# Interleaving large and small experts in the graded expert loop, with finer half sizes, 16-row moves and swapped add targets

A Trainium2 kernel in raw Bass, reviewed for correctness before it was run.

## The reference

~~~python
import numpy as np
import jax
import jax.numpy as jnp
def _softmax(x, axis=-1):
    return jax.nn.softmax(x, axis=axis)
def _gelu(x):
    return jax.nn.gelu(x, approximate=True)
def _silu(x):
    return jax.nn.silu(x)
def _sigmoid(x):
    return jax.nn.sigmoid(x)
def _layernorm(x, axis=-1, eps=1e-05):
    m = jnp.mean(x, axis=axis, keepdims=True)
    v = jnp.var(x, axis=axis, keepdims=True)
    return (x - m) / jnp.sqrt(v + eps)
def _scatter_add(tgt, idx, src, axis=0):
    return tgt.at[idx].add(src)
def _segment_sum(src, seg, n):
    return jax.ops.segment_sum(src, seg, n)
kernel_name = 'mk_seq_preln_d1_jaxref_r8_daf3a8'
def setup_inputs(seed: int=0):
    np.random.seed(seed)
    _w = jnp.asarray
    def _L0_attn_setup():
        import jax, jax.numpy as jnp
        import numpy as np
        D_MODEL = 256
        N_HEADS = 16
        HEAD_DIM = D_MODEL // N_HEADS
        WINDOW = 32
        G = 16
        LN_EPS = 1e-05
        def _sparse_mask(T, dtype=jnp.float32):
            i = jnp.arange(T)[:, None]
            j = jnp.arange(T)[None, :]
            band = (j <= i) & (j >= i - WINDOW + 1)
            neg = jnp.array(-jnp.inf, dtype)
            mask = jnp.full((G + T, G + T), neg, dtype)
            mask = mask.at[:G, :].set(0.0)
            mask = mask.at[:, :G].set(0.0)
            mask = mask.at[G:, G:].set(jnp.where(band, jnp.array(0.0, dtype), neg))
            return mask
        key = jax.random.key(seed)
        ks = jax.random.split(key, 6)
        B, T, D = (2, 256, D_MODEL)
        s = 1.0 / np.sqrt(D)
        return {'x': jax.random.normal(ks[0], (B, T, D), jnp.float32), 'global_tokens': jax.random.normal(ks[1], (1, G, D), jnp.float32) * 0.02, 'ln_scale': jnp.ones((D,), jnp.float32), 'ln_bias': jnp.zeros((D,), jnp.float32), 'Wq': jax.random.normal(ks[2], (D, D), jnp.float32) * s, 'Wk': jax.random.normal(ks[3], (D, D), jnp.float32) * s, 'Wv': jax.random.normal(ks[4], (D, D), jnp.float32) * s, 'Wo': jax.random.normal(ks[5], (D, D), jnp.float32) * s}
    _L0_attn_in = _L0_attn_setup()
    def _L0_ffn_setup():
        import jax, jax.numpy as jnp
        import numpy as np
        TOP_K = 6
        CAP_FACTOR = 2
        def _shared_swiglu(x, wg, wu, wd):
            return jax.nn.silu(x @ wg.T) * (x @ wu.T) @ wd.T
        key = jax.random.key(seed)
        ks = jax.random.split(key, 8)
        B, S, D, E, F, FS = (4, 256, 256, 64, 176, 352)
        scale = jnp.float32(0.02)
        return {'hidden_states': jax.random.normal(ks[0], (B, S, D), jnp.float32), 'gate_w': jax.random.normal(ks[1], (E, D), jnp.float32) * scale, 'w_gate': jax.random.normal(ks[2], (E, F, D), jnp.float32) * scale, 'w_up': jax.random.normal(ks[3], (E, F, D), jnp.float32) * scale, 'w_down': jax.random.normal(ks[4], (E, D, F), jnp.float32) * scale, 'sh_gate': jax.random.normal(ks[5], (FS, D), jnp.float32) * scale, 'sh_up': jax.random.normal(ks[6], (FS, D), jnp.float32) * scale, 'sh_down': jax.random.normal(ks[7], (D, FS), jnp.float32) * scale}
    _L0_ffn_in = _L0_ffn_setup()
    _d = {'L0_attn_x': _L0_attn_in['x'], 'L0_attn_global_tokens': _L0_attn_in['global_tokens'], 'L0_attn_ln_scale': _L0_attn_in['ln_scale'], 'L0_attn_ln_bias': _L0_attn_in['ln_bias'], 'L0_attn_Wq': _L0_attn_in['Wq'], 'L0_attn_Wk': _L0_attn_in['Wk'], 'L0_attn_Wv': _L0_attn_in['Wv'], 'L0_attn_Wo': _L0_attn_in['Wo'], 'L0_ffn_gate_w': _L0_ffn_in['gate_w'], 'L0_ffn_w_gate': _L0_ffn_in['w_gate'], 'L0_ffn_w_up': _L0_ffn_in['w_up'], 'L0_ffn_w_down': _L0_ffn_in['w_down'], 'L0_ffn_sh_gate': _L0_ffn_in['sh_gate'], 'L0_ffn_sh_up': _L0_ffn_in['sh_up'], 'L0_ffn_sh_down': _L0_ffn_in['sh_down']}
    _x0 = _d['L0_attn_x']
    _d['L0_attn_x'] = jax.random.normal(jax.random.fold_in(jax.random.key(seed), 1), (1, 2048, 256), dtype=_x0.dtype)
    del _x0
    return _d
def reference(L0_attn_x, L0_attn_global_tokens, L0_attn_ln_scale, L0_attn_ln_bias, L0_attn_Wq, L0_attn_Wk, L0_attn_Wv, L0_attn_Wo, L0_ffn_gate_w, L0_ffn_w_gate, L0_ffn_w_up, L0_ffn_w_down, L0_ffn_sh_gate, L0_ffn_sh_up, L0_ffn_sh_down):
    def _L0_attn_ref(x, global_tokens, ln_scale, ln_bias, Wq, Wk, Wv, Wo):
        import jax, jax.numpy as jnp
        import numpy as np
        D_MODEL = 256
        N_HEADS = 16
        HEAD_DIM = D_MODEL // N_HEADS
        WINDOW = 32
        G = 16
        LN_EPS = 1e-05
        def _sparse_mask(T, dtype=jnp.float32):
            i = jnp.arange(T)[:, None]
            j = jnp.arange(T)[None, :]
            band = (j <= i) & (j >= i - WINDOW + 1)
            neg = jnp.array(-jnp.inf, dtype)
            mask = jnp.full((G + T, G + T), neg, dtype)
            mask = mask.at[:G, :].set(0.0)
            mask = mask.at[:, :G].set(0.0)
            mask = mask.at[G:, G:].set(jnp.where(band, jnp.array(0.0, dtype), neg))
            return mask
        B, T, D = x.shape
        residual = x
        mu = jnp.mean(x, axis=-1, keepdims=True)
        var = jnp.mean(jnp.square(x - mu), axis=-1, keepdims=True)
        xn = (x - mu) * jax.lax.rsqrt(var + LN_EPS) * ln_scale + ln_bias
        g = jnp.broadcast_to(global_tokens, (B, G, D))
        xg = jnp.concatenate([g, xn], axis=1)
        def proj(W):
            return (xg @ W.T).reshape(B, G + T, N_HEADS, HEAD_DIM)
        Q, K, V = (proj(Wq), proj(Wk), proj(Wv))
        scale = HEAD_DIM ** (-0.5)
        scores = jnp.einsum('bqhd,bkhd->bhqk', Q, K) * scale
        scores = scores + _sparse_mask(T, scores.dtype)[None, None]
        attn = jax.nn.softmax(scores, axis=-1)
        out = jnp.einsum('bhqk,bkhd->bqhd', attn, V).reshape(B, G + T, D)
        out = out[:, G:] @ Wo.T
        return out + residual
    def _L0_ffn_ref(hidden_states, gate_w, w_gate, w_up, w_down, sh_gate, sh_up, sh_down):
        import jax, jax.numpy as jnp
        import numpy as np
        TOP_K = 6
        CAP_FACTOR = 2
        def _shared_swiglu(x, wg, wu, wd):
            return jax.nn.silu(x @ wg.T) * (x @ wu.T) @ wd.T
        B, S, D = hidden_states.shape
        E = gate_w.shape[0]
        x = hidden_states.reshape(-1, D)
        N = x.shape[0]
        A = N * TOP_K
        C = CAP_FACTOR * ((A + E - 1) // E)
        scores = jax.nn.softmax(x @ gate_w.T, axis=-1)
        topk_w, topk_idx = jax.lax.top_k(scores, TOP_K)
        topk_w = topk_w / (topk_w.sum(-1, keepdims=True) + 1e-20)
        flat_e = topk_idx.reshape(-1)
        flat_w = topk_w.reshape(-1)
        order = jnp.argsort(flat_e)
        se = flat_e[order]
        st = order // TOP_K
        sw = flat_w[order]
        counts = jnp.bincount(flat_e, length=E)
        offsets = jnp.cumsum(counts) - counts
        pos = jnp.arange(A) - offsets[se]
        valid = pos < C
        pos_c = jnp.minimum(pos, C - 1)
        buf = jnp.zeros((E, C, D), x.dtype).at[se, pos_c].add(jnp.where(valid[:, None], x[st], jnp.zeros((), x.dtype)))
        g = jnp.einsum('ecd,efd->ecf', buf, w_gate)
        u = jnp.einsum('ecd,efd->ecf', buf, w_up)
        eo = jnp.einsum('ecf,edf->ecd', jax.nn.silu(g) * u, w_down)
        gathered = eo[se, pos_c] * (sw * valid.astype(sw.dtype))[:, None]
        y = jnp.zeros_like(x).at[st].add(gathered).reshape(B, S, D)
        return y + _shared_swiglu(hidden_states, sh_gate, sh_up, sh_down)
    x = L0_attn_x
    x = x + _L0_attn_ref(_layernorm(x, axis=-1), L0_attn_global_tokens, L0_attn_ln_scale, L0_attn_ln_bias, L0_attn_Wq, L0_attn_Wk, L0_attn_Wv, L0_attn_Wo)
    x = x + _L0_ffn_ref(_layernorm(x, axis=-1), L0_ffn_gate_w, L0_ffn_w_gate, L0_ffn_w_up, L0_ffn_w_down, L0_ffn_sh_gate, L0_ffn_sh_up, L0_ffn_sh_down)
    return x
_drawn_inputs = setup_inputs
def setup_inputs(seed=0):
    import zlib
    import numpy as np
    out = dict(_drawn_inputs(seed))
    spreads = {'L0_attn_ln_scale': (1.0, 0.2), 'L0_attn_ln_bias': (0.0, 0.1)}
    factors = {'L0_attn_global_tokens': 26.376,
     'L0_ffn_gate_w': 8.0,
     'L0_ffn_w_gate': 8.0,
     'L0_ffn_w_up': 8.0,
     'L0_ffn_w_down': 8.0,
     'L0_ffn_sh_gate': 5.791,
     'L0_ffn_sh_up': 5.729,
     'L0_ffn_sh_down': 5.73}
    for name, (base, spread) in spreads.items():
        noise = np.random.default_rng([zlib.crc32(name.encode()), seed]).standard_normal(out[name].shape)
        drawn = base * np.exp(spread * noise) if base else spread * noise
        out[name] = jnp.asarray(drawn.astype(out[name].dtype))
    for name, factor in factors.items():
        out[name] = (out[name] * factor).astype(out[name].dtype)
    return out
~~~

## The kernel before

This version passed the check below.

Parts that the change does not touch are left out, as marked.

~~~python
from contextlib import ExitStack
import concourse.bass as bass
from concourse import mybir
F32 = mybir.dt.float32
BF16 = mybir.dt.bfloat16
I32 = mybir.dt.int32
U32 = mybir.dt.uint32
ALU = mybir.AluOpType
ACT = mybir.ActivationFunctionType
AX = mybir.AxisListType
P = 128
T, D = 2048, 256
NT = T // P
DC = D // P
H, HD, G, WIN = 16, 16, 16, 32
BLK = 64
NB = P // BLK
WK = WIN + BLK
NK = WK + G
RG = 4
NJ = H // RG
HV = HD + 1
EX, TOPK, F, FS = 64, 6, 176, 352
CAP = 2 * ((T * TOPK + EX - 1) // EX)
MAIN = 256
TPE = CAP // P
FT = F - P
W1C = 2 * P + 64 + FT
META = D
ROW = 272
ZW = 2176
ZN = EX * P * ROW // (P * ZW)
LN_EPS = 1e-5
SM_SCALE = float(HD) ** -0.5
NEG = -1e30
BIG = 1 << 15
UN = 4
FC = 3
NL = 2
NTL = 4
NPAIR = (NT - NL - NTL) // 2
NTP = NTL // 2
NQ = NT // 4
WARM = (10, 3, 2)
PIECES = ((0, 1), (1, 3), (4, 4), (8, 4), (12, 4))
NORMED = (0, 1, NQ, 2 * NQ)
BY_DVE = range(2, 6)
FSP = FC * P
AHEAD = 12
LEVELS = ((4, 128), (4, 120), (8, 112), (12, 104), (12, 96), (8, 88), (4, 80))
HALF = [P] * AHEAD + [h for n, h in LEVELS for _ in range(n)]
KEY = 1 << 18
WSLOT = 2 * W1C + 2 * D
class Step:
    def __init__(self, off, i=None, coef=0):
        self.off, self.i, self.coef = off, i, coef
    def __add__(self, n):
        return Step(self.off + n, self.i, self.coef)
    def __sub__(self, n):
        return self + -n
    def times(self, per, n=0):
        const = per * self.off + n
        return const if self.i is None else self.i * (per * self.coef) + const
    def turn(self, per, n=0, ring=UN):
        const = per * (self.off // ring) + n
        return const if self.i is None else self.i * (per * self.coef // ring) + const
    @property
    def slot(self):
        return self.off % UN
    @property
    def odd(self):
        return self.off % 2
    def first(self, n=1):
        return self.i is None and self.off < n
def build(nc, x, glob, ln_s, ln_b, wq, wk, wv, wo, gate, w1, w2, shg, shu, shd, out):
    rows = nc.dram_tensor("expert_rows", (EX * CAP, ROW), F32, kind="Internal").ap()
    acc_b = nc.dram_tensor("acc_b", (T, D), F32, kind="Internal").ap()
    with ExitStack() as ctx:
        def sb(name, shape, dt=F32):
            return ctx.enter_context(nc.sbuf_tensor(name, shape, dt))
        def sem(name):
            return ctx.enter_context(nc.semaphore(name))
        def sem2(name, n=2):
            return [sem(f"{name}{j}") for j in range(n)]
        PS = ctx.enter_context(nc.psum_tensor("PS", [P, 8, 512], F32))
# ... lines 86 to 94 left out
        parity = sb("parity", [P, 2])
        iota_e = sb("iota_e", [P, EX])
        token1 = sb("token1", [P, NT])
        lns = sb("lns", [P, 2, DC])
# ... lines 99 to 104 left out
        XN = sb("XN", [P, 2, D])
# ... lines 106 to 121 left out
        QT = sb("QT", [P, 2, DC, NB, 2, BLK])
        KW = sb("KW", [P, 2, DC, NB, NK])
        VS = sb("VS", [P, UN, H, HV])
        VW = sb("VW", [P, UN, NB, H, HV])
        SMX = sb("SMX", [P, NT * D])
        SM = SMX[:, 0:2 * H * NK].rearrange("p (t h k) -> p t h k", t=2, h=H)
        XA = SMX[:, 0:NTL * D].rearrange("p (t d) -> p t d", t=NTL)
        smax = sb("smax", [P, 2, H])
        PT = sb("PT", [P, RG, NJ, P])
        rden = sb("rden", [P, H])
        AO = sb("AO", [P, 2, D])
        AOT = sb("AOT", [P, 2, DC, P])
        X1 = sb("X1", [P, NT, D])
        XR = sb("XR", [P, UN, ROW])
# ... lines 136 to 139 left out
        etop = sb("etop", [P, TOPK])
        esum = sb("esum", [P, 1])
        wsum = sb("wsum", [P, 1])
        winv = sb("winv", [P, 1])
        top = sb("top", [P, 8])
        topi = sb("topi", [P, 8], U32)
        hot = sb("hot", [P, 2, TOPK, EX], BF16)
        half = sb("half", [P, TOPK // 2, EX], BF16)
        hotp = sb("hotp", [P, TOPK, EX])
        M = sb("M", [P, 2, EX], BF16)
        Macc = sb("Macc", [P, EX], BF16)
        place = sb("place", [P, TOPK])
        over = sb("over", [P, TOPK])
        slotf = sb("slotf", [P, TOPK])
        slot = sb("slot", [P, UN, TOPK], I32)
        expert_col = sb("expert_col", [EX, P])
        tie = sb("tie", [EX, EX])
        room = sb("room", [1, EX])
        count_e = sb("count_e", [EX, 1])
        diag = sb("diag", [EX, EX])
        key_row = sb("key_row", [EX, EX])
        key_col = sb("key_col", [EX, 1])
        above = sb("above", [EX, EX])
        rank = sb("rank", [EX, 1])
        at_rank = sb("at_rank", [EX, EX])
        by_rank = sb("by_rank", [P, EX])
        ids = sb("ids", [1, EX], I32)
        excess = sb("excess", [1, EX])
        most = sb("most", [1, 1])
        spill = sb("spill", [1, 1])
        crowded = sb("crowded", [1, 1], I32)
        TH = sb("TH", [P, FC, P])
        SG1 = sb("SG1", [P, FC, P])
        SH = sb("SH", [P, FC, P])
        TH2 = sb("TH2", [P, FC, 2 * P])
        SG2 = sb("SG2", [P, FC, 2 * P])
        SH2 = sb("SH2", [P, FC, 2 * P])
        W1 = sb("W1", [P, UN, DC, W1C])
        W2 = sb("W2", [P, UN, 2, D])
        XG = sb("XG", [P, UN, 2, ROW])
        XET = sb("XET", [P, 2, DC, MAIN])
# ... lines 181 to 184 left out
        SL = sb("SL", [P, 2, 2, MAIN])
        HE = sb("HE", [P, 2, 2, MAIN])
        YE = sb("YE", [P, UN, 2, D])
        zero = sb("zero", [P, ZW])
        XB = sb("XB", [P, NT, D])
# ... lines 190 to 235 left out
        cnt_done, order_const = sem("cnt_done"), sem("order_const")
        rank_ready, order_done, order_ready = sem("rank_ready"), sem("order_done"), sem("order_ready")
        routed = sem("routed")
        g_done, u_done = sem("g_done"), sem("u_done")
# ... lines 240 to 242 left out
        sh_mul, shd_done, sh_add = sem("sh_mul"), sem("shd_done"), sem("sh_add")
        b_ready, out_filled = sem("b_ready"), sem("out_filled")
        ew_loaded = sem2("ew_loaded", AHEAD)
        w2_doubled = sem("w2_doubled")
# ... lines 247 to 277 left out
        LB, LP, LC, LD, LE, LF = 1, 2, 3, 4, 5, 6
# ... lines 279 to 293 left out
        def pair_home(p):
            return (SG2, 6) if p in (NPAIR - 1, NPAIR + 1) else (SH2, 7)
        def vw_all(b):
            return 48 * (b // UN + 1) - (16 if b % UN == 0 else 0)
        def in_flight(engine, step, even):
            if not even:
# ... lines 300 to 303 left out
                step(Step(p))
            with engine.Fori(0, EX // AHEAD - 2) as i:
                for j in range(AHEAD):
                    step(Step(AHEAD + j, i, AHEAD))
            for p in range(AHEAD * (EX // AHEAD - 1), EX):
                step(Step(p))
        def rest_in_flight(engine, step):
            with engine.Fori(0, EX // AHEAD) as i:
                for j in range(AHEAD):
                    step(Step(EX + j, i, AHEAD))
            for p in range(EX + EX // AHEAD * AHEAD, 2 * EX):
                step(Step(p))
        def has(e, end):
            return e.i is not None or 0 <= e.off < end
        def even_half(e):
            return P
        def graded_half(e):
            return HALF[e.off]
        def home(e):
            return e.off % AHEAD
        def adds_before(e, nt):
            return e.turn(32) if nt == 2 else e.turn(16, 16 * EX // UN)
        def sums_before(e, nt):
            return e.times(2) if nt == 2 else e.times(1, EX)
        def tokens(v, b, n):
            return v[b * P:(b + n) * P, :].rearrange("(t p) d -> p t d", p=P)
        TAIL = (4, 7)
        NE = 3
        ctx.enter_context(nc.allow_low_precision(reason="whole numbers up to 16"))
        block = ctx.enter_context(nc.Block())
        def zero_piece(engine, t, k):
            dst = rows.rearrange("(e t p) r -> t e (p r)", t=TPE, p=P)[t].rearrange("e (h w) -> e h w", h=2)
            return engine.dma_start(dst[:, :, k * ZW:(k + 1) * ZW], zero[:, :])
        @block.sync
        def _(sp):
            def piece(q):
                t, n = PIECES[q]
# ... lines 341 to 343 left out
            sp.dma_start(lns[:, 0, :], ln_s).then_inc(ln_loaded, 16)
            sp.dma_start(lns[:, 1, :], ln_b).then_inc(ln_loaded, 16)
            for q in range(1, len(PIECES)):
                piece(q)
            chunk = "(c p) n -> p c n"
            for dst, src in ((wo_s, wo), (gate_s, gate)):
                sp.dma_start(dst[:, :, :], src.rearrange(chunk, p=P)).then_inc(wog_loaded, 16)
            sp.dma_start(shg_s[:, :, 0:FS], shg.rearrange(chunk, p=P)).then_inc(sh_loaded, 16)
            sp.dma_start(shu_s[:, :, 0:FS], shu.rearrange(chunk, p=P)).then_inc(sh_loaded, 16)
            sp.dma_start(shd_s[:, 0:2, :], shd[0:2 * P, :].rearrange(chunk, p=P)).then_inc(sh_loaded, 16)
            sp.dma_start(shd_s[0:FS - 2 * P, 2, :], shd[2 * P:FS, :]).then_inc(sh_loaded, 16)
            def weights(e, j):
                sp.dma_start(W1S[j], w1[bass.ds(e, 1)].rearrange("e p c n -> p (e c) n")).then_inc(ew_loaded[j], 16)
                sp.dma_start(W2S[j][:, 0, :], w2[bass.ds(e, 1), 0:P].rearrange("e p n -> p (e n)")).then_inc(ew_loaded[j], 16)
                sp.dma_start(W2S[j][0:FT, 1, :], w2[bass.ds(e, 1), P:F].rearrange("e p n -> p (e n)"))\
                  .then_inc(ew_loaded[j], 16)
            slots = rows.rearrange("(e s) r -> e s r", e=EX)
            def expert_rows(e, j, first, nt, half=P):
                h = (half + 15) // 16 * 16
                sp.dma_start(XG[0:h, j, 0:nt, :],
                             slots[bass.ds(e, 1), first:first + nt * h, :].rearrange("e (p t) r -> p (e t) r", t=nt))\
                  .then_inc(xg_loaded[j], 16)
            def expert(p):
                return sp.value_load(ids[0:1, bass.ds(p, 1)], min_val=0, max_val=EX - 1)
            def step(s):
                a = s
                if live(a):
                    sp.wait_ge(v_evac, a + 1)
                    if a >= UN:
                        sp.wait_ge(pv_done, RG * (a - UN + 1))
                    v = a % UN
                    sp.dma_start(VW[WIN:WK, v, 0], VS[0:BLK, a % UN]).then_inc(vw_loaded[v], 16)
                    sp.dma_start(VW[0:WK, v, 1], VS[BLK - WIN:P, a % UN]).then_inc(vw_loaded[v], 16)
                    if a > 0:
                        sp.dma_start(VW[0:WIN, v, 0], VS[P - WIN:P, (a - 1) % UN]).then_inc(vw_loaded[v], 16)
                if s == LF + 2:
                    for j in range(UN):
# ... lines 381 to 426 left out
            with sp.Else():
                for p in range(EX - UN):
                    sp.wait_ge(et_done, p + 1)
                    sp.wait_ge(idx_ready, p + 1)
                    n = p + UN
                    expert_rows(n if n < AHEAD else expert(n), n % UN, 0, 2, HALF[n])
                    if p + AHEAD < EX:
                        sp.wait_ge(dn_done, p + 1)
                        weights(expert(p + AHEAD), p % AHEAD)
            sp.wait_ge(adds_closed, 1)
            sp.dma_start(XA[:, :, :], tokens(out, NT - NTL, NTL)).then_inc(rest_loaded, 16)
            sp.dma_start(XB[:, 0:NTL, :], tokens(acc_b, NT - NTL, NTL)).then_inc(rest_loaded, 16)
            for k in range(NTP):
                b = NT - NTL + 2 * k
# ... lines 441 to 444 left out
        def _(pe):
            def warm(n):
                for _ in range(n):
                    pe.matmul(PS[0:WK, 5, 0:P], ident[:, 0:WK], ident[:, :], start=True, stop=True)
            pe.wait_ge(ident_ready, 1)
            warm(WARM[0])
# ... lines 451 to 462 left out
            def queries_keys(a, e1):
                if a > 0:
                    pe.wait_ge(qk_evac, a)
                else:
                    pe.wait_ge(wq_loaded, 16)
                pe.wait_ge(xt_evac, a + 1)
# ... lines 469 to 476 left out
            def step(s):
                a, b1, b2, c, d1, d2, e1, e2 = (s - k for k in (0, LB, LP, LC, LD, LE, LE, LF))
                if live(b1):
                    pe.wait_ge(qk_evac, b1 + 1)
                    if b1 == 0:
                        pe.wait_ge(glob_evac, 1)
                    else:
                        pe.wait_ge(s_read, RG * b1)
                    if b1 > 1:
                        pe.wait_ge(pt_evac, RG * (b1 - 1))
                    for half in range(2):
                        for k in range(DC):
                            for w in range(NB):
                                for g in (2 * half, 2 * half + 1):
                                    r = slice(32 * g, 32 * g + 32)
                                    mm = pe.matmul(S_ps[:, g, NB * k + w, :],
                                                   QT[r, b1 % 2, k, w].rearrange("p e q -> p (e q)"),
                                                   KW[r, b1 % 2, k, w, :], start=True, stop=True)
                        mm.then_inc(s_done, 1)
                if live(d1):
# ... lines 497 to 505 left out
                if live(a):
                    if a in BY_DVE:
                        pe.wait_ge(xn_by_dve, a - BY_DVE.start + 1)
                    else:
                        pe.wait_ge(xn_ready, a + 1 - (len(BY_DVE) if a >= BY_DVE.stop else 0))
                    if c >= 0:
                        pe.wait_ge(ao_ready, c + 1)
                    if a == 0:
                        pe.wait_ge(ident_ready, 1)
                    else:
                        pe.wait_ge(xt_evac, a)
                    for k in range(DC):
                        mm = pe.transpose(XT_ps[:, k, :], XN[:, a % 2, k * P:(k + 1) * P], ident[:, :])
                    mm.then_inc(xt_done, 1)
                    if a == 0:
                        global_keys()
                    elif a < LP:
                        warm(WARM[1])
                    if a < LP:
# ... lines 525 to 586 left out
                if live(d2):
# ... lines 588 to 590 left out
                    pe.matmul(pos_ps, tri[:, :], M[:, d2 % 2, :], start=True, stop=False)
                    pe.matmul(pos_ps, ones[:, :], Macc[:, :], start=False, stop=True).then_inc(pos_done, 1)
                if live(b2):
                    transposes(2)
# ... lines 595 to 662 left out
            B = NT - 1
            def placed(d2):
# ... lines 665 to 668 left out
                pe.matmul(last_pos_ps, tri[:, :], M[:, d2 % 2, :], start=True, stop=False)
                pe.matmul(last_pos_ps, ones[:, :], Macc[:, :], start=False, stop=True).then_inc(pos_done, 1)
            def rows_turned(d1):
                pe.wait_ge(x2_ready, d1 + 1)
# ... lines 673 to 744 left out
            for p in range(3, NPAIR):
                if p == 3:
                    pe.wait_ge(macc_ready, NT)
                    pe.wait_ge(gexp_ready, NT)
                    pe.wait_ge(topi_ready, NT)
                    pe.matmul(cnt_ps, ones[:, :], Macc[:, :], start=True, stop=True).then_inc(cnt_done, 1)
                if p == 4:
                    pe.wait_ge(rank_ready, 1)
                    pe.wait_ge(x2t_evac, NT)
                    pe.matmul(order_ps, expert_col[:, :], at_rank[:, :], start=True, stop=True)
                    pe.matmul(sorted_ps, count_e[:, :], at_rank[:, :], start=True, stop=True).then_inc(order_done, 1)
                pair_gate(p)
                pair_up(p, pair_halves())
# ... lines 758 to 760 left out
            full = pe.value_load(crowded[0:1, 0:1], min_val=0, max_val=T)
            def experts(nt, end, half):
                def rows_t(e):
                    h = half(e)
# ... lines 765 to 772 left out
                def hidden(e):
# ... lines 774 to 786 left out
                    mm.then_inc(gt_done, 1)
                def down(e):
                    j, q, h = home(e), e.odd, half(e)
                    pe.wait_ge(h_ready, e.times(2, 2))
# ... lines 791 to 835 left out
        def _(act):
# ... lines 837 to 955 left out
            B = NT - 1
# ... lines 957 to 991 left out
            full = act.value_load(crowded[0:1, 0:1], min_val=0, max_val=T)
            def experts(nt, end, half):
                def silus(e):
                    q, n = e.odd, nt * half(e)
# ... lines 996 to 1043 left out
        def _(dve):
# ... lines 1045 to 1051 left out
            class Chain:
                def __init__(self, sem, s, per, base=0):
                    self.sem, self.s, self.per, self.n, self.base = sem, s, per, 0, base
                def __call__(self, ins, held=False):
# ... lines 1056 to 1098 left out
            def residual(c):
# ... lines 1100 to 1108 left out
                link(dve.bn_aggr(mv3[:, :], stats3[:, :]))
                dve.tensor_scalar(veps[:, :], mv3[:, 1:2], LN_EPS, None, ALU.add).then_inc(var_ready, 1)
            def weights(d2):
                wts = XR[:, d2 % UN, META + TOPK:META + 2 * TOPK]
# ... lines 1113 to 1115 left out
                link(dve.reciprocal(winv[:, :], wsum[:, :]))
                dve.tensor_scalar(wts, etop[:, :], winv[:, 0:1], None, ALU.mult).then_inc(wts_ready, 1)
            def marks(d2, ps=pos_ps):
                dve.wait_ge(pos_done, d2 + 1)
                signal(dve.tensor_tensor(hotp[:, :, :], hot[:, d2 % 2],
                                         ps.unsqueeze(1).broadcast_to([P, TOPK, EX]), ALU.mult), pos_read, d2 + 1)
            def choice(d1):
# ... lines 1123 to 1125 left out
                link(dve.max(top[:, :], gate_ps))
                dve.tensor_scalar(gmax[:, :], top[:, 0:1], -1.0, None, ALU.mult).then_inc(gmax_ready, 1)
                signal(dve.max_index(topi[:, :], top[:, :], gate_ps), topi_ready, d1 + 1)
            def slots(d2):
                link(dve.tensor_reduce(place[:, :], hotp[:, :, :], AX.X, ALU.add))
                link(dve.tensor_scalar(over[:, :], place[:, :], float(CAP - 1), float(BIG), ALU.is_gt, ALU.mult))
                link(dve.scalar_tensor_tensor(out=slotf[:, :], in0=XR[:, d2 % UN, META:META + TOPK], scalar=float(CAP),
                                              in1=place[:, :], op0=ALU.mult, op1=ALU.add))
                if d2 >= UN:
                    dve.wait_ge(slot_stored[d2 % UN], 96 * (d2 // UN))
                signal(dve.tensor_tensor(slot[:, d2 % UN, :], slotf[:, :], over[:, :], ALU.add), slot_ready, d2 + 1)
            def lists(d1):
# ... lines 1138 to 1141 left out
                n = TOPK // 2
                link(dve.tensor_tensor(hot[:, d1 % 2], iota_e[:, :].unsqueeze(1).broadcast_to([P, TOPK, EX]),
                                       idx.unsqueeze(2).broadcast_to([P, TOPK, EX]), ALU.is_equal))
                link(dve.tensor_tensor(half[:, :, :], hot[:, d1 % 2, 0:n, :], hot[:, d1 % 2, n:2 * n, :], ALU.add))
                link(dve.tensor_tensor(half[:, 0, :], half[:, 0, :], half[:, 1, :], ALU.add))
                signal(dve.tensor_tensor(M[:, d1 % 2, :], half[:, 0, :], half[:, 2, :], ALU.add), m_ready, d1 + 1)
            def rows(c):
                dve.wait_ge(var_ready, c + 1)
# ... lines 1150 to 1161 left out
            def step(s):
                b1, b2, c, d1, d2, e1, e2 = (s - k for k in (LB, LP, LC, LD, LE, LE, LF))
                if live(b1):
                    if b1 == 0:
                        dve.wait_ge(mask_ready, 1)
                        mk = mask[:, :, :].unsqueeze(1).broadcast_to([P, DC, NB, NK])
                    else:
                        mk = mask[:, 1, :].unsqueeze(1).broadcast_to([P, NJ, NK])
                    for g in range(RG):
# ... lines 1171 to 1184 left out
                if live(b1):
                    for k in range(2):
# ... lines 1187 to 1189 left out
                        h = slice(8 * k, 8 * k + 8)
                        dve.tensor_reduce(smax[:, b1 % 2, h], SM[:, b1 % 2, h, :], AX.X, ALU.max, negate=True)\
                           .then_inc(max_ready, 1)
                if live(b1) and b1 + 2 in BY_DVE:
# ... lines 1194 to 1258 left out
            B = NT - 1
# ... lines 1260 to 1284 left out
            weights(B)
            marks(B, last_pos_ps)
            slots(B)
            pair_product(2)
            pair_hidden(2)
            pair_add(1)
            def ranks():
                eye = ident[0:EX, 0:EX]
                dve.wait_ge(cnt_done, 1)
                dve.wait_ge(order_const, 1)
                link(dve.tensor_tensor(diag[:, :], cnt_ps[0:EX, :], eye, ALU.mult))
                link(dve.tensor_reduce(count_e[:, :], diag[:, :], AX.X, ALU.add))
                link(dve.scalar_tensor_tensor(out=key_row[:, :], in0=cnt_ps[0:EX, :], scalar=float(EX), in1=tie[:, :],
                                              op0=ALU.mult, op1=ALU.add))
                link(dve.tensor_tensor(diag[:, :], key_row[:, :], eye, ALU.mult))
                link(dve.tensor_reduce(key_col[:, :], diag[:, :], AX.X, ALU.add))
                link(dve.tensor_scalar(above[:, :], key_row[:, :], key_col[:, 0:1], None, ALU.is_gt))
                link(dve.tensor_reduce(rank[:, :], above[:, :], AX.X, ALU.add))
                dve.tensor_scalar(at_rank[:, :], iota_e[0:EX, :], rank[:, 0:1], None, ALU.is_equal).then_inc(rank_ready, 1)
            def order():
                dve.wait_ge(order_done, 1)
                link(dve.tensor_tensor(excess[:, :], sorted_ps, room[:, :], ALU.subtract))
                link(dve.tensor_reduce(most[:, :], excess[:, :], AX.X, ALU.max))
                link(dve.tensor_scalar(spill[:, :], most[:, :], 0.0, None, ALU.max))
                link(dve.tensor_copy(crowded[:, :], spill[:, :]))
                link(dve.tensor_copy(ids[:, :], order_ps[0:1, :]))
                dve.tensor_copy(by_rank[:, :], order_ps).then_inc(order_ready, 1)
            for p in range(3, NPAIR):
                if p == 3:
                    ranks()
                if p == 4:
                    order()
                pair_product(p)
                pair_hidden(p)
                if p < NPAIR - 1:
                    pair_add(p - 1)
            dve.wait_ge(order_ready, 1)
            full = dve.value_load(crowded[0:1, 0:1], min_val=0, max_val=T)
            def experts(nt, end, half):
                def choices(e):
                    h = half(e)
                    j = e.slot
                    link = Chain(dve_e, e, NE)
                    dve.wait_ge(xg_loaded[j], e.turn(16, 16))
                    if not e.first(UN):
                        dve.wait_ge(y_stored[j], adds_before(e, nt))
                    idx, wts = (XG[0:h, j, 0:nt, META + k * TOPK:META + (k + 1) * TOPK] for k in range(2))
                    token = XG[0:h, j, 0:nt, META + 2 * TOPK]
                    hh = hit[0:h, 0:nt, :]
                    which = e if nt == 2 else e - EX
                    link(dve.scalar_tensor_tensor(out=hh, in0=idx, scalar=by_rank[0:h, bass.ds(which.times(1), 1)], in1=wts,
                                                  op0=ALU.is_equal, op1=ALU.mult))
                    link(dve.tensor_reduce(wsel[0:h, j, 0:nt], hh, AX.X, ALU.add))
                    link(dve.tensor_scalar(lost[0:h, 0:nt], token, 0.0, float(BIG), ALU.is_equal, ALU.mult))
                    dve.scalar_tensor_tensor(out=dest[0:h, j, 0:nt], in0=lost[0:h, 0:nt], scalar=-1.0, in1=token,
                                             op0=ALU.add, op1=ALU.add).then_inc(idx_ready, 1)
                    link.end()
                def rows_t(e):
                    n = nt * half(e)
                    dve.wait_ge(et_done, e.times(1, 1))
                    if not e.first(2):
                        dve.wait_ge(gt_done, e.times(1, -1))
                    dve.tensor_copy(XET[:, e.odd, :, 0:n],
                                    PS[:, e.odd, :].rearrange("p (c n) -> p c n", c=DC)[:, :, 0:n]).then_inc(et_evac, 1)
                def product(e):
                    q, n = e.odd, nt * half(e)
                    dve.wait_ge(silu_ready, e.times(2, 1))
                    if not e.first(2):
# ... lines 1353 to 1355 left out
                def tail_products(e):
                    q, h = e.odd, half(e)
                    dve.wait_ge(silu_ready, e.times(2, 2))
                    for t in range(nt):
# ... lines 1360 to 1363 left out
                def step(e):
# ... lines 1365 to 1368 left out
                    if has(e + 1, end):
                        tail_products(e + 1)
                        choices(e + 1)
                first = Step(0 if nt == 2 else EX)
                rows_t(first)
                rows_t(first + 1)
# ... lines 1375 to 1380 left out
                if nt == 1:
                    rest_in_flight(dve, step)
                else:
                    in_flight(dve, step, half is even_half)
            with dve.If(full > 0):
                experts(2, EX, even_half)
# ... lines 1387 to 1399 left out
            dve.wait_ge(rest_loaded, 32)
            dve.wait_ge(out_filled, 16 * 3)
            signal(dve.tensor_tensor(X1[:, NT - NTL:NT, :], XA[:, :, :], XB[:, 0:NTL, :], ALU.add), rest_summed, 1)
            pair_add(NPAIR)
            pair_add(NPAIR + 1)
        @block.gpsimd
        def _(pool):
# ... lines 1407 to 1412 left out
            link(pool.memset(ident[:, :], 0.0))
            pool.affine_select(out=ident[:, :], in_=ident[:, :], compare_op=ALU.not_equal, fill=1.0, base=0,
                               pattern=[[-1, P]], channel_multiplier=1).then_inc(ident_ready, 1)
            pool.iota(iota_e[:, :], pattern=[[1, EX]], base=0, channel_multiplier=0, allow_small_or_imprecise_dtypes=True)
            pool.iota(token1[:, :], pattern=[[P, NT]], base=1, channel_multiplier=1,
                      allow_small_or_imprecise_dtypes=True).then_inc(init_done, 1)
            def norms(first, n):
                r = slice(first, first + n)
                mean, var, p = mv1[:, r, 0], mv1[:, r, 1], power[:, 0:n]
                pool.wait_ge(var1_ready, first + n)
                link(pool.tensor_scalar(vt1[:, r], var, 1.0 + LN_EPS, LN_EPS * LN_EPS, ALU.mult, ALU.add))
                pool.tensor_scalar(neg1[:, r], mean, -1.0, None, ALU.mult)
                link(pool.tensor_tensor(scale1[:, r], vt1[:, r], p, ALU.pow))
                pool.tensor_tensor(shift1[:, r], neg1[:, r], scale1[:, r], ALU.mult).then_inc(norm_ready, 1)
            def residual_norms(first, n):
                r = slice(first, first + n)
                var, p = mv1[:, r, 1], power[:, 0:n]
                link(pool.tensor_scalar(rt2[:, r], var, LN_EPS, None, ALU.add))
                link(pool.tensor_tensor(rt1[:, r], rt2[:, r], p, ALU.pow))
                pool.tensor_tensor(res_shift[:, r], neg1[:, r], rt1[:, r], ALU.mult)
                pool.tensor_scalar(res_scale[:, r], rt1[:, r], 1.0, None, ALU.add).then_inc(res_ready, 1)
            norms(0, 1)
            pool.memset(tri[:, :], 1.0)
            link(pool.memset(mask[:, :, :], 0.0))
            for e in range(2):
                mk = mask[e * BLK:(e + 1) * BLK, :, 0:WK]
                link(pool.affine_select(out=mk, in_=mk, compare_op=ALU.is_gt, fill=NEG, base=0,
                                        pattern=[[0, NB], [1, WK]], channel_multiplier=-1))
                link(pool.affine_select(out=mk, in_=mk, compare_op=ALU.is_ge, fill=NEG, base=WIN,
                                        pattern=[[0, NB], [-1, WK]], channel_multiplier=1))
            pool.memset(mask[:, 0, 0:WIN], NEG).then_inc(mask_ready, 1)
            norms(1, NQ - 1)
            link(pool.affine_select(out=tri[:, :], in_=tri[:, :], compare_op=ALU.is_gt, fill=0.0, base=0,
                                    pattern=[[1, P]], channel_multiplier=-1))
            pool.wait_ge(zero_ready, 1)
            pool.wait_ge(wq_loaded, 16)
            pool.wait_ge(wog_loaded, 16 * 2)
            for k in range(ZN):
                zero_piece(pool, 0, k).then_inc(tile_zeroed[0], 16)
            norms(NQ, NQ)
            norms(2 * NQ, 2 * NQ)
            residual_norms(0, NQ)
            residual_norms(NQ, NT - NQ)
            for k in range(ZN):
                zero_piece(pool, 1, k).then_inc(tile_zeroed[1], 16)
            def order_constants():
                pool.iota(expert_col[:, :], pattern=[[0, P]], base=0, channel_multiplier=1, allow_small_or_imprecise_dtypes=True)
                link(pool.iota(tie[:, 0:AHEAD], pattern=[[-1, AHEAD]], base=AHEAD, channel_multiplier=0,
                               allow_small_or_imprecise_dtypes=True))
                pool.tensor_scalar(tie[:, 0:AHEAD], tie[:, 0:AHEAD], float(KEY), None, ALU.mult)
                first = 0
                for n, h in ((AHEAD, P),) + LEVELS:
                    pool.memset(room[:, first:first + n], 2.0 * h)
                    first += n
                pool.iota(tie[:, AHEAD:EX], pattern=[[-1, EX - AHEAD]], base=EX - 1 - AHEAD, channel_multiplier=0,
                          allow_small_or_imprecise_dtypes=True).then_inc(order_const, 1)
            def step(s):
                b1, c, d1, d2 = s - LB, s - LC, s - LD, s - LE
                def root(c):
                    pool.wait_ge(var_ready, c + 1)
                    if c > 0:
                        pool.wait_ge(x2_ready, c)
                    pool.tensor_tensor(rstd3[:, :], veps[:, :], power[:, 0:1], ALU.pow).then_inc(rstd_ready, 1)
                if live(c) and c < NT - 1:
                    root(c)
                if s == LF + 3:
                    order_constants()
                if c * 2 in range(ZN):
                    for k in (2 * c, 2 * c + 1):
                        zero_piece(pool, 2, k).then_inc(tile_zeroed[2], 16)
                if live(d1):
                    if d1 >= UN:
# ... lines 1485 to 1487 left out
                if live(d2):
# ... lines 1489 to 1498 left out
                    if live(b1):
                        pool.wait_ge(s_done, 2 * (b1 + 1))
                    elif b1 == NT + 1:
                        pool.wait_ge(pv_done, RG * NT)
                    for k in range(TOPK):
                        if c == NT - 1 and k == TOPK // 2:
                            root(c)
                        pool.indirect_dma_start(rows, bass.IndirectOffsetOnAxis(ap=slot[:, d2 % UN, k:k + 1], axis=0),
                                                XR[:, d2 % UN, :], None, bounds_check=EX * CAP - 1,
                                                oob_is_err=False).then_inc(slot_stored[d2 % UN], 16)
            steps(step)
# ... lines 1510 to 1512 left out
            def fill(b, n):
                pool.dma_start(tokens(out, b, n), X1[:, b:b + n, :]).then_inc(out_filled, 16)
            pool.wait_ge(x1_ready, NT)
            fill(NT - NTL, NTL)
            pool.wait_ge(sh_add, 2 * NQ)
            fill(0, 2 * NQ)
            pool.wait_ge(order_ready, 1)
            full = pool.value_load(crowded[0:1, 0:1], min_val=0, max_val=T)
            def added(e, target, nt, h):
                for t in range(nt):
                    hold(pool, y_ready, sums_before(e, nt) + (t + 1))
                    pool.indirect_dma_start(target, bass.IndirectOffsetOnAxis(ap=dest[0:h, e.slot, t:t + 1], axis=0),
                                            YE[0:h, e.slot, t, :], None, bounds_check=T - 1, oob_is_err=False,
                                            compute_op=ALU.add).then_inc(y_stored[e.slot], 16)
            def main(e, h):
                hold(pool, idx_ready, e.times(1, 1))
                if not e.first(2):
                    before = e - 2
                    hold(pool, y_stored[before.slot], before.turn(32, 32))
                added(e, acc_b if e.odd else out, 2, h)
            def main_even(e):
                main(e, P)
            def main_graded(e):
                main(e, HALF[e.off])
            def rest(e):
                hold(pool, idx_ready, e.times(1, 1))
                before = e - 1
                hold(pool, y_stored[before.slot], before.turn(16, 16 * EX // UN + 16))
                added(e, out, 1, P)
            pool.wait_ge(sh_add, 3 * NQ)
            fill(2 * NQ, NQ)
            pool.wait_ge(b_ready, 16)
            pool.wait_ge(out_filled, 16 * 3)
            def close(nt):
                for j in range(UN):
                    pool.wait_ge(y_stored[j], 16 * nt * EX // UN)
                pool.sem_inc(adds_closed, 1)
            def fold():
                def piece(v):
                    return v[0:(NT - NTL) * P, :].rearrange("(p n) d -> p (n d)", p=P).rearrange("p (k w) -> p k w", w=4 * D)
                pool.dma_start(piece(out), piece(acc_b), accum_op=ALU.add, max_dma_last_dim=4096).then_inc(folded, 16)
            with pool.If(full > 0):
                in_flight(pool, main_even, True)
                for j in range(UN):
                    pool.wait_ge(y_stored[j], 32 * EX // UN)
                rest_in_flight(pool, rest)
                close(3)
            with pool.Else():
                in_flight(pool, main_graded, False)
                close(2)
            fold()
            pool.wait_ge(folded, 16)
def kernel(**inputs):
# ... lines 1566 to 1588 left out
    for name, v in data:
        v = _np.ascontiguousarray(v)
        arrays[f"in_{name}"] = v
        args.append(nc.dram_tensor(f"in_{name}", v.shape, _mybir.dt.from_np(v.dtype), kind="ExternalInput").ap())
    args.append(nc.dram_tensor("out", (T, D), F32, kind="ExternalOutput").ap())
# ... lines 1594 to 1597 left out
~~~

## The change

After the twelve prefetched experts, the rest are visited alternately from the large and the small end of the count ranking, so that neighbouring steps balance. A `rank_at` table maps places to ranks for the one-hot, and `room` is laid out by place. The half sizes become finer, in steps of 4, while row loads, index work and scatter-adds cover a multiple of 16 rows. Even places now add into `acc_b` and odd ones into `out`, so the first scatter-add need not wait until `out` is filled.

~~~diff
--- before.py
+++ after.py
@@ -46,10 +46,14 @@
 NORMED = (0, 1, NQ, 2 * NQ)
 BY_DVE = range(2, 6)
 FSP = FC * P
 AHEAD = 12
-LEVELS = ((4, 128), (4, 120), (8, 112), (12, 104), (12, 96), (8, 88), (4, 80))
-HALF = [P] * AHEAD + [h for n, h in LEVELS for _ in range(n)]
+LEVELS = ((1, 128), (2, 124), (2, 116), (6, 108), (7, 104), (7, 100), (7, 96), (7, 92), (3, 88), (5, 84), (5, 80))
+BY_RANK = [P] * AHEAD + [h for n, h in LEVELS for _ in range(n)]
+def rank_of(place):
+    j = place - AHEAD
+    return place if j < 0 else EX - 1 - j // 2 if j % 2 else AHEAD + j // 2
+HALF = [BY_RANK[rank_of(p)] for p in range(EX)]
 KEY = 1 << 18
 WSLOT = 2 * W1C + 2 * D
 class Step:
     def __init__(self, off, i=None, coef=0):
@@ -154,8 +158,9 @@
         slot = sb("slot", [P, UN, TOPK], I32)
         expert_col = sb("expert_col", [EX, P])
         tie = sb("tie", [EX, EX])
         room = sb("room", [1, EX])
+        rank_at = sb("rank_at", [EX, EX])
         count_e = sb("count_e", [EX, 1])
         diag = sb("diag", [EX, EX])
         key_row = sb("key_row", [EX, EX])
         key_col = sb("key_col", [EX, 1])
@@ -318,8 +323,10 @@
         def even_half(e):
             return P
         def graded_half(e):
             return HALF[e.off]
+        def moved(half):
+            return (half + 15) // 16 * 16
         def home(e):
             return e.off % AHEAD
         def adds_before(e, nt):
             return e.turn(32) if nt == 2 else e.turn(16, 16 * EX // UN)
@@ -358,9 +365,9 @@
                 sp.dma_start(W2S[j][0:FT, 1, :], w2[bass.ds(e, 1), P:F].rearrange("e p n -> p (e n)"))\
                   .then_inc(ew_loaded[j], 16)
             slots = rows.rearrange("(e s) r -> e s r", e=EX)
             def expert_rows(e, j, first, nt, half=P):
-                h = (half + 15) // 16 * 16
+                h = moved(half)
                 sp.dma_start(XG[0:h, j, 0:nt, :],
                              slots[bass.ds(e, 1), first:first + nt * h, :].rearrange("e (p t) r -> p (e t) r", t=nt))\
                   .then_inc(xg_loaded[j], 16)
             def expert(p):
@@ -1299,9 +1306,9 @@
                 link(dve.tensor_tensor(diag[:, :], key_row[:, :], eye, ALU.mult))
                 link(dve.tensor_reduce(key_col[:, :], diag[:, :], AX.X, ALU.add))
                 link(dve.tensor_scalar(above[:, :], key_row[:, :], key_col[:, 0:1], None, ALU.is_gt))
                 link(dve.tensor_reduce(rank[:, :], above[:, :], AX.X, ALU.add))
-                dve.tensor_scalar(at_rank[:, :], iota_e[0:EX, :], rank[:, 0:1], None, ALU.is_equal).then_inc(rank_ready, 1)
+                dve.tensor_scalar(at_rank[:, :], rank_at[:, :], rank[:, 0:1], None, ALU.is_equal).then_inc(rank_ready, 1)
             def order():
                 dve.wait_ge(order_done, 1)
                 link(dve.tensor_tensor(excess[:, :], sorted_ps, room[:, :], ALU.subtract))
                 link(dve.tensor_reduce(most[:, :], excess[:, :], AX.X, ALU.max))
@@ -1321,9 +1328,9 @@
             dve.wait_ge(order_ready, 1)
             full = dve.value_load(crowded[0:1, 0:1], min_val=0, max_val=T)
             def experts(nt, end, half):
                 def choices(e):
-                    h = half(e)
+                    h = moved(half(e))
                     j = e.slot
                     link = Chain(dve_e, e, NE)
                     dve.wait_ge(xg_loaded[j], e.turn(16, 16))
                     if not e.first(UN):
@@ -1459,12 +1466,21 @@
                 pool.iota(expert_col[:, :], pattern=[[0, P]], base=0, channel_multiplier=1, allow_small_or_imprecise_dtypes=True)
                 link(pool.iota(tie[:, 0:AHEAD], pattern=[[-1, AHEAD]], base=AHEAD, channel_multiplier=0,
                                allow_small_or_imprecise_dtypes=True))
                 pool.tensor_scalar(tie[:, 0:AHEAD], tie[:, 0:AHEAD], float(KEY), None, ALU.mult)
-                first = 0
-                for n, h in ((AHEAD, P),) + LEVELS:
-                    pool.memset(room[:, first:first + n], 2.0 * h)
-                    first += n
+                big, small = (room[:, AHEAD:EX].rearrange("p (i t) -> p t i", t=2)[:, t] for t in range(2))
+                n = (EX - AHEAD) // 2
+                pool.memset(room[:, 0:AHEAD], 2.0 * P)
+                for i in range(n):
+                    if i == 0 or BY_RANK[AHEAD + i] != BY_RANK[AHEAD + i - 1]:
+                        pool.memset(big[:, i:n], 2.0 * BY_RANK[AHEAD + i])
+                    if i == 0 or BY_RANK[EX - 1 - i] != BY_RANK[EX - i]:
+                        pool.memset(small[:, i:n], 2.0 * BY_RANK[EX - 1 - i])
+                pool.iota(rank_at[:, 0:AHEAD], pattern=[[1, AHEAD]], base=0, channel_multiplier=0,
+                          allow_small_or_imprecise_dtypes=True)
+                up, down = (rank_at[:, AHEAD:EX].rearrange("p (i t) -> p t i", t=2)[:, t] for t in range(2))
+                pool.iota(up, pattern=[[1, n]], base=AHEAD, channel_multiplier=0, allow_small_or_imprecise_dtypes=True)
+                pool.iota(down, pattern=[[-1, n]], base=EX - 1, channel_multiplier=0, allow_small_or_imprecise_dtypes=True)
                 pool.iota(tie[:, AHEAD:EX], pattern=[[-1, EX - AHEAD]], base=EX - 1 - AHEAD, channel_multiplier=0,
                           allow_small_or_imprecise_dtypes=True).then_inc(order_const, 1)
             def step(s):
                 b1, c, d1, d2 = s - LB, s - LC, s - LD, s - LE
@@ -1528,22 +1544,23 @@
                 hold(pool, idx_ready, e.times(1, 1))
                 if not e.first(2):
                     before = e - 2
                     hold(pool, y_stored[before.slot], before.turn(32, 32))
-                added(e, acc_b if e.odd else out, 2, h)
+                elif e.odd:
+                    pool.wait_ge(out_filled, 16 * 3)
+                added(e, out if e.odd else acc_b, 2, h)
             def main_even(e):
                 main(e, P)
             def main_graded(e):
-                main(e, HALF[e.off])
+                main(e, moved(HALF[e.off]))
             def rest(e):
                 hold(pool, idx_ready, e.times(1, 1))
                 before = e - 1
                 hold(pool, y_stored[before.slot], before.turn(16, 16 * EX // UN + 16))
-                added(e, out, 1, P)
+                added(e, acc_b, 1, P)
             pool.wait_ge(sh_add, 3 * NQ)
             fill(2 * NQ, NQ)
             pool.wait_ge(b_ready, 16)
-            pool.wait_ge(out_filled, 16 * 3)
             def close(nt):
                 for j in range(UN):
                     pool.wait_ge(y_stored[j], 16 * nt * EX // UN)
                 pool.sem_inc(adds_closed, 1)
~~~

## The check

The check is the build for the chip, then a run in the instruction-level simulator with its race detector on. The run must end, and the outputs must be finite and agree with the reference within bounds. The ways it can end:

A. it passes
B. a data race: two accesses to the same memory (SBUF, PSUM or DRAM) that nothing orders, a PSUM bank conflict among them
C. a semaphore race: a wait that different increments can meet, or an increment or clear that is not ordered with a wait and can change what the wait sees
D. deadlock or hang: instructions wait on each other for ever, whether the build finds the cycle, the simulator stops, or the run times out
E. NaN or inf turns up in an output or on the way
F. wrong values: finite, but they differ from the reference by more than the check allows
G. a read of memory that was never written or still holds another tile's data, or an access out of bounds
H. the build refuses the kernel: no space, an operand or instruction that the hardware rules do not allow, or a check of the builder such as low-precision accumulation
I. the chip stops the program with an error

## The review, before the run

**Place and rank tables.** The counts in `LEVELS` sum to 52 = EX − AHEAD. `rank_of` sends 12→12, 13→63, 14→13, …, 62→37, 63→38, which is a bijection.
- On the chip, `up` holds 12..37 at even offsets and `down` holds 63..38 at odd offsets, which is the same map.
- `at_rank` compares `rank_at` with `rank`, so `order_ps`, `sorted_ps`, `by_rank` and `ids` are all indexed by place. `HALF[p]` and `room` use the same index.
- `BY_RANK[EX - i]` is guarded at i = 0 by the short circuit.
- If a count exceeds its room, `crowded` selects the even path. That path uses P everywhere and is correct for any place order.

**Order of the constants.** DVE waits on `order_const` in `ranks()` before it reads `rank_at`. The increment sits on the last Pool iota. The earlier Pool writes are covered the way the unlinked `room` memsets were before.

**Least trusted place: the `room` memsets.** `pool.memset(big[:, i:n], …)` rewrites the tail of the previous memset, six times for `big` and four for `small`, with no `link` between.
- These are write-after-write on one engine, on partition 0 only, so a single Q7 core performs all of them in order. No Pool instruction reads the result.
- The Trainium skill's GPSIMD page warns of a read of partitions that a different core wrote, which is not this case.
- The accepted code already relies on completion in order within an engine: unlinked `neg1` is read after a later link. PE `warm` also rewrites one PSUM region without waits.
- A strict detector could still object, because every earlier Pool overwrite here, such as `mask`, comes after a link.

**Rows between half and moved.** Half 124 moves 128 rows, 108 moves 112, 100 moves 112, 92 and 84 move 96.
- `XG` is loaded for `moved(half)` rows, and `choices` now reads exactly that many.
- Partition p holds slots 2p and 2p+1. With count ≤ 2·half, the extra rows are zeroed rows with token 0, so `dest` = 32767, beyond `bounds_check=T - 1`, and they are skipped.
- The extra `YE` rows are not written by this expert. Places 0–11 use 128 rows and fill all four slots three times, so the bytes are finite and initialised.
- Those writes precede the DMA through `y_ready`. The next writer of the slot waits on `y_stored`.
- Odd places now grow from 80 to 96. Their buffers were written full width by places 1–11, and compute reads only the `n = nt * half(e)` columns just produced.

**Rings.** `choices` rewrites `dest` and `wsel` only after `y_stored[j]` reaches `adds_before`. SP reloads `XG` only after `et_done` and `idx_ready`. Both cover the wider row range.

**Add targets.** Place 0 adds into `acc_b` after `b_ready`. Place 1 takes the new branch `elif e.odd: pool.wait_ge(out_filled, 16 * 3)`, and three fills of 16 make 48.
- Place 3 and later odd places follow on Pool, each waiting for the add two places before. The even path also starts with static steps, so it meets the same branch.
- `rest` adds into `acc_b` after all main adds have landed, each waiting for its predecessor.
- `fold` and the tail sum use `out + acc_b`, which is symmetric in the swap. DVE keeps its own `out_filled` wait before it rewrites `X1`.

**Counts.** The DMA count per expert, the `y_stored` totals and the `NE` links are unchanged. Nothing new can deadlock.

**Build.** `rank_at` costs 256 bytes per partition in a kernel that reuses buffers closely, which is a small risk. Strided iota and memset outputs are plain free-axis steps. fp32 operands stay aligned, and the column counts `nt * half` stay at or below 256.

**Numerics.** Only the order of the fp32 adds changes.

Chances: A 61, B 24, C 2, D 2, E 1, F 3, G 3, H 4, I 0.

Forecast: A

## The result

The version failed with a data race.

~~~text
RaceCondition: Single-core race (core 0)
WRITE(room) without proper synchronization with prior op WRITE(room) which is Pool instruction #111, but this WRITE is only synchronized with Pool instructions through #108.
Prior Instruction I-15682 :  PL Memset out=[dt.float32@room_set+12:[[64, 1], [2, 26]]] mode=Const constant=1132462080 
Current Instruction I-15684 :  PL Memset out=[dt.float32@room_set+14:[[64, 1], [2, 25]]] mode=Const constant=1131937792 
~~~

## The repair

A later version passed the same check. Against the failing version:

~~~diff
--- before.py
+++ after.py
@@ -1,10 +1,11 @@
 from contextlib import ExitStack
+from itertools import groupby
 import concourse.bass as bass
 from concourse import mybir
 F32 = mybir.dt.float32
 BF16 = mybir.dt.bfloat16
 I32 = mybir.dt.int32
 U32 = mybir.dt.uint32
 ALU = mybir.AluOpType
 ACT = mybir.ActivationFunctionType
 AX = mybir.AxisListType
@@ -1464,23 +1465,24 @@
                 zero_piece(pool, 1, k).then_inc(tile_zeroed[1], 16)
             def order_constants():
                 pool.iota(expert_col[:, :], pattern=[[0, P]], base=0, channel_multiplier=1, allow_small_or_imprecise_dtypes=True)
                 link(pool.iota(tie[:, 0:AHEAD], pattern=[[-1, AHEAD]], base=AHEAD, channel_multiplier=0,
                                allow_small_or_imprecise_dtypes=True))
                 pool.tensor_scalar(tie[:, 0:AHEAD], tie[:, 0:AHEAD], float(KEY), None, ALU.mult)
                 big, small = (room[:, AHEAD:EX].rearrange("p (i t) -> p t i", t=2)[:, t] for t in range(2))
                 n = (EX - AHEAD) // 2
                 pool.memset(room[:, 0:AHEAD], 2.0 * P)
-                for i in range(n):
-                    if i == 0 or BY_RANK[AHEAD + i] != BY_RANK[AHEAD + i - 1]:
-                        pool.memset(big[:, i:n], 2.0 * BY_RANK[AHEAD + i])
-                    if i == 0 or BY_RANK[EX - 1 - i] != BY_RANK[EX - i]:
-                        pool.memset(small[:, i:n], 2.0 * BY_RANK[EX - 1 - i])
+                for places, halves in ((big, BY_RANK[AHEAD:AHEAD + n]), (small, BY_RANK[AHEAD + n:][::-1])):
+                    first = 0
+                    for h, run in groupby(halves):
+                        last = first + len(list(run))
+                        pool.memset(places[:, first:last], 2.0 * h)
+                        first = last
                 pool.iota(rank_at[:, 0:AHEAD], pattern=[[1, AHEAD]], base=0, channel_multiplier=0,
                           allow_small_or_imprecise_dtypes=True)
                 up, down = (rank_at[:, AHEAD:EX].rearrange("p (i t) -> p t i", t=2)[:, t] for t in range(2))
                 pool.iota(up, pattern=[[1, n]], base=AHEAD, channel_multiplier=0, allow_small_or_imprecise_dtypes=True)
                 pool.iota(down, pattern=[[-1, n]], base=EX - 1, channel_multiplier=0, allow_small_or_imprecise_dtypes=True)
                 pool.iota(tie[:, AHEAD:EX], pattern=[[-1, EX - AHEAD]], base=EX - 1 - AHEAD, channel_multiplier=0,
                           allow_small_or_imprecise_dtypes=True).then_inc(order_const, 1)
             def step(s):
                 b1, c, d1, d2 = s - LB, s - LC, s - LD, s - LE
~~~

## Which parts matter

Each of these was run through the same check:

- only the part of the repair at lines 2 to 2 (from `import concourse.bass as bass`) of the failing version: failed with a data race, as before

## Why

**The lines at fault.** In `order_constants()` the change fills `room` with nested tails. `pool.memset(big[:, i:n], 2.0 * BY_RANK[AHEAD + i])` runs whenever the half changes, and each one starts at `i` and runs to the end `n`. Every later memset of `big` therefore rewrites bytes that the earlier ones wrote. None of them is wrapped in `link`, so no wait separates them.

**The arithmetic of the message.** `EX - AHEAD` is 52, so `n` is 26. `big` takes every second element of `room` from element 12.
- At `i == 0` the memset covers 26 elements from offset 12, with value 2 × 128 = 256.0. This is the printed prior instruction: `room_set+12:[[64, 1], [2, 26]]`, and constant 1132462080 is 0x43800000, the bits of 256.0.
- The `small` memset at `i == 0` comes between them in the code. It uses the odd elements and does not overlap.
- At `i == 1` the half becomes 124. The memset covers 25 elements from offset 14, with value 248.0. This is the printed current instruction: constant 1131937792 is 0x43780000.

The two share elements 14, 16, …, 62.

**Why the detector sees no order.** It says that the current write is synchronised only through Pool instruction #108, while the prior write is #111. Counting back in the code from the `big` memset gives `room[:, 0:AHEAD]` as #110, the `tensor_scalar` on `tie` as #109 and the linked `iota` of `tie` as #108. That `link` is the last wait before the memsets, which fits the number. The helper's own text is left out, so this rests on the count.

The earlier version also wrote `room` with unlinked memsets, but as `room[:, first:first + n]` with `first += n`. Those ranges were disjoint, so nothing needed ordering.

**The repair.** The `groupby` loop writes each run of equal halves once: `pool.memset(places[:, first:last], 2.0 * h)` followed by `first = last`. The slices are disjoint within `big` and within `small`. Those two interleave without touching, and `room[:, 0:AHEAD]` lies below both. Each element now has one writer.

This cures the fault and does more than silence the check, because no pair of overlapping writes remains. The values are the same as before: `BY_RANK[AHEAD:AHEAD + n]` is the upper half in order, and `BY_RANK[AHEAD + n:][::-1]` is the lower half from rank 63 down to 38.

The line `from itertools import groupby` is needed only so that the new loop can run. The run of a part, listed as line 2 to 2, still failed with a data race, so the import alone changes nothing. The loop is the only other change.

The rest of the original change stays as it was in the version that passed: `rank_at`, the `rank_of` order, `moved(half)`, the swapped `out` and `acc_b`, and the moved wait on `out_filled`. None of it caused this failure.

**What is not settled.** The run stopped at the first pair. By the code, `big` gets seven memsets and `small` five, so more overlaps would follow; whether each would be reported is not run. Keeping the nested tails and putting `link` around each memset should also order them, at the cost of a wait each (not run).

## On a chip

This is not settled: the Trainium skill's GPSIMD page says that an instruction's completion, which includes its writes having landed, does not hold back the next Pool instruction, but it measures harm only for a read of another core's partitions. `room` lies on one partition, hence one Q7 core, and nothing shown says whether that core's two writes can land out of order. If an earlier `big` memset landed last, `room` would be too large, `crowded` could stay 0 for an expert over its half, and rows would come out wrong; this last part rests on the code alone.

## The review in hindsight

The review found the exact lines and called them the least trusted place, yet gave a data race only 24 and forecast a pass.

The step that went wrong is "so a single Q7 core performs all of them in order. No Pool instruction reads the result." Order of start was taken for order of landing, and the absence of a reader was taken to excuse a write over a write. Neither was checked.

The two precedents offered did not bear on the case. An unlinked `neg1` is covered because a later linked instruction's wait reaches back past it; here no wait lies between the two writes. PE `warm` is another engine. The comparison with the earlier unlinked `room` memsets was made for DVE's read after `order_const`, and there it holds; it says nothing about overlapping writes, since those memsets were disjoint, by `first += n`.

The best evidence was in the review's own last remark on these memsets, that the earlier Pool overwrites come after a `link`. In the code shown this holds but for `rstd3`, which `root` rewrites after its own semaphore waits. The clearest is `pool.memset(mask[:, 0, 0:WIN], NEG)`, a pure write over a write, which follows a linked `affine_select`. Setting `big[:, 0:n]` beside `big[:, 1:n]` with no `link` between them showed the break in that rule before any run.

## What to carry to other kernels

When a fill is rewritten from disjoint pieces into "fill all, then overwrite the tail", treat each overlap as a write-after-write that needs a wait or an explicit drain, even on one engine such as Pool, on one partition and with no reader in between. For each overlapping pair, look for a wait before the second write that reaches the first. Writing every element once removes the overlap between those writes, and for these `room` memsets, all on Pool and on one partition, that was enough, as the repaired version shows; the order against earlier users of the buffer and later readers still has to be checked.
